# A change to a kernel

A Trainium2 kernel in raw Bass. Each change is traced through the code before it is run; then its result is given, and at the end why.

## The inputs

From the reference program:

~~~python
kernel_name = 'mk_cond_seq_d2_seqx_r4_374a93'
~~~

The reference program's inputs, by name, type and shape:

~~~text
x: float32 [16, 256, 256]
cond_1024: float32 [16, 256]
mask_BxS_bf0: bool [16, 256]
L0_cond_Wqkv: float32 [256, 768]
L0_cond_Wproj: float32 [256, 256]
L0_cond_bproj: float32 [256]
L0_cond_W1: float32 [256, 1024]
L0_cond_b1: float32 [1024]
L0_cond_W2: float32 [1024, 256]
L0_cond_b2: float32 [256]
L0_cond_g1: float32 [256]
L0_cond_be1: float32 [256]
L0_cond_g2: float32 [256]
L0_cond_be2: float32 [256]
L0_cond_Wada: float32 [256, 1536]
L0_cond_bada: float32 [1536]
L1_cond_w_adaln1: float32 [512, 256]
L1_cond_b_adaln1: float32 [512]
L1_cond_w_adaln2: float32 [512, 256]
L1_cond_b_adaln2: float32 [512]
L1_cond_wq: float32 [256, 256]
L1_cond_bq: float32 [256]
L1_cond_wk: float32 [256, 256]
L1_cond_bk: float32 [256]
L1_cond_wv: float32 [256, 256]
L1_cond_bv: float32 [256]
L1_cond_wo: float32 [256, 256]
L1_cond_bo: float32 [256]
L1_cond_w1: float32 [1024, 256]
L1_cond_b1: float32 [1024]
L1_cond_w2: float32 [256, 1024]
L1_cond_b2: float32 [256]
~~~

## The kernel

This version passes the check below. Parts that the changes do not touch are left out, as marked.

~~~python
import concourse.bass as bass
from concourse import mybir
from contextlib import ExitStack
LAYERS, B, T, D = 2, 16, 256, 256
H, HD = 16, 16
F = 4 * D
P = 128
NF, NM, NT = D // P, F // P, T // P
EPS = 1e-5
SCALE = HD ** -0.5
BIG = -1e30
GROUP = 4
NG = H // GROUP
SLOTS = H // 2
SBUFS = 4
LAG = 6
ROW_MASK, ROW_MAX, ROWS = 3 * HD, 3 * HD + 1, 3 * HD + 3
COLS, _at = {}, 0
# ... lines 19 to 21 left out
    COLS[_name] = (_at, _n)
    _at += _n
NCOLS = _at
A1, B1, G1, GB1, A2, B2, G2, GB2 = range(8)
class Step:
    def __init__(self, const, reg=None, stride=0):
        self.const, self.reg, self.stride = const, reg, stride
    def __sub__(self, k):
        return Step(self.const - k, self.reg, self.stride)
    def within(self, n):
        return self.reg is not None or 0 <= self.const < n
    def mod(self, m):
        return self.const % m
    def half(self):
        return Step(self.const // 2, self.reg, self.stride // 2)
    def count(self, each, plus=0):
        v = self.const * each + plus
        if self.reg is not None:
            return self.reg * (self.stride * each) + v
        return v if v > 0 else None
def wait(eng, sem, value):
    if value is not None:
        eng.wait_ge(sem, value)
# ... lines 45 to 49 left out
    last = n + stages - 1
    first = stages - 1
# ... lines 52 to 58 left out
        yield Step(t)
def head_place(h):
# ... lines 61 to 67 stand in the diff
    with ExitStack() as ctx:
        def sb(name, shape, dt=fp32):
            return ctx.enter_context(nc.sbuf_tensor(name, shape, dt))
        def bank(name):
            return ctx.enter_context(nc.psum_tensor(name, [P, 512], fp32))
# ... lines 73 to 96 stand in the diff
        probs = sb("probs", [P, 8, 512])
        stats = sb("stats", [P, 2, NT, 6])
# ... lines 99 to 125 stand in the diff
        half_power = sb("half_power", [P, CT])
        q_dram = nc.dram_tensor("q_dram", (2, 2, P, NF * T), fp32, kind="Internal").ap()
        k_dram = nc.dram_tensor("k_dram", (2, 2, P, NF * T), fp32, kind="Internal").ap()
        mask_dram = nc.dram_tensor("mask_dram", (B, T), fp32, kind="Internal").ap()
        s_bank = [bank(f"s_bank{i}") for i in range(2)]
        st_bank = [bank(f"st_bank{i}") for i in range(2)]
        o_bank = [bank(f"o_bank{i}") for i in range(2)]
        g_bank = [bank(f"g_bank{i}") for i in range(2)]
# ... lines 134 to 139 stand in the diff
        vones_set = sem("vones_set")
        chain = sem("chain")
        expneg = sem("expneg")
        silu_ready = sem("silu_ready")
        mods_ready = sem("mods_ready")
        setup_done = sem("setup_done")
        maskf_ready = sem("maskf_ready")
        mask_stored = sem("mask_stored")
# ... lines 148 to 151 left out
        m_shifted = sem("m_shifted")
        mv_ready = sem("mv_ready")
# ... lines 154 to 159 stand in the diff
        v_ready = sem("v_ready")
        q_hi = sem("q_hi")
        k_hi = sem("k_hi")
        q_lo = sem("q_lo")
        k_lo = sem("k_lo")
        v_copied = sem("v_copied")
        q_stored = sem("q_stored")
# ... lines 167 to 176 left out
        negmaxT_copied = sem("negmaxT_copied")
        st_ready = sem("st_ready")
        exp_done = sem("exp_done")
        pv_done = sem("pv_done")
        o_copied = sem("o_copied")
        oT_ready = sem("oT_ready")
# ... lines 183 to 189 stand in the diff
        x_added = sem("x_added")
        m_stats = sem("m_stats")
        m_mv = sem("m_mv")
# ... lines 193 to 201 stand in the diff
        m_added = sem("m_added")
# ... lines 203 to 209 stand in the diff
        def xrows(b, tiles, first=0):
            at = b.count(NT * D, first * D)
            return x_sb[:, bass.ds(0 if at is None else at, tiles * D)]
        def in_layer(layer, b):
# ... lines 214 to 222 stand in the diff
            for i in range(4):
# ... lines 224 to 246 stand in the diff
                c, a = t - 3, t - 1
                if c.within(B):
# ... lines 249 to 254 left out
                if a.within(B):
# ... lines 256 to 273 left out
                    for half in (0, 1):
# ... lines 275 to 277 left out
                        sp.dma_start(dst[0:HD], src[0]).then_inc(stack_loaded[par], 16)
                        sp.dma_start(dst[HD:3 * HD], src).then_inc(stack_loaded[par], 16)
# ... lines 280 to 285 left out
                                .then_inc(mask_loaded[par], 16)
            for layer in range(LAYERS):
# ... lines 288 to 296 stand in the diff
                             x_sb[:, bass.ds(i * (CT * D), CT * D)].rearrange("p (t d) -> p t d", d=D))\
                    .then_inc(out_stored, 16)
            sp.wait_ge(out_stored, 16 * NCH)
        @block.tensor
        def _(pe):
            mm, transpose = nc.tensor.matmul, nc.tensor.transpose
            pe.wait_ge(vec_loaded, 16 * VEC_LOADS)
# ... lines 304 to 328 stand in the diff
                which = USES[at][1]
                for back in range(1, 6 * len(USES)):
                    ago, pos = divmod(at - back, len(USES))
                    user, its, behind, emptied, each = USES[pos]
                    when = t - (behind - ago)
                    if its == which and when.within(B):
                        g = in_layer(layer, when)
                        pe.wait_ge(emptied, g.count(each, 1 if user == "oT0" else each))
                        return g_bank[which]
                return g_bank[which]
# ... lines 339 to 387 left out
            def step(layer, t):
                a, b, c, d = t - 1, t - 2, t - 3, t - 4
                ga, gb, gc, gd = (in_layer(layer, s) for s in (a, b, c, d))
                for s in range(H):
# ... lines 392 to 405 left out
                    if s == 1 and c.within(B):
                        pe.wait_ge(negmax_ready, gc.count(1, 1))
                        bank = take(layer, t, "negmaxT")
                        for i in range(NT):
                            src = negmax[:, gc.mod(2), i].bitcast(fp32).rearrange("p a b s -> p (a b s)")
                            last = transpose(bank[0:32, i * P:(i + 1) * P], src, ident[:])
                        last.then_inc(negmaxT_ready, 1)
# ... lines 413 to 433 stand in the diff
                            pe.wait_ge(o_copied, gd.count(NG, NG))
                        bank = take(layer, t, f"oT{i}")
# ... lines 436 to 438 left out
                        last.then_inc(oT_ready, 1)
                    if s == 10 and c.within(B):
                        attend(layer, gc, 0)
                    if s == 11 and d.within(B):
                        pe.wait_ge(attn_ready, gd.count(2, 2))
                        bank = take(layer, t, "attnT")
                        for f in range(NF):
                            for i in range(NT):
                                last = transpose(bank[:, f * T + i * P:f * T + (i + 1) * P],
# ... lines 448 to 459 stand in the diff
                    if s == 15 and d.within(B):
                        pe.wait_ge(y_copied, gd.count(1, 1))
                        bank = take(layer, t, "yT")
                        for i in range(NT):
                            for f in range(NF):
# ... lines 465 to 476 stand in the diff
                ga, gb, gc = (s - (-NCH * layer) for s in (a, b, c))
# ... lines 478 to 484 stand in the diff
                        last.then_inc(m_xT, 1)
                for m in range(NM):
                    if m == NM // 2 and c.within(NCH):
                        pe.wait_ge(m_ycopied, gc.count(2, 2))
                        for i in range(2):
                            wait(pe, m_added, gc.count(2))
# ... lines 491 to 495 left out
                            last.then_inc(m_yT, 1)
                    if b.within(NCH):
# ... lines 498 to 521 stand in the diff
        @block.scalar
# ... lines 523 to 531 stand in the diff
                ga, gc, gd = (in_layer(layer, s) for s in (a, c, d))
                def exponentials(g, h):
                    act.wait_ge(st_ready, g.count(H, h + 1))
                    wait(act, pv_done, g.count(NG, h // GROUP - 1))
# ... lines 536 to 538 left out
                def outputs(g, r):
                    act.wait_ge(pv_done, g.count(NG, r + 1))
                    if r == 0:
                        wait(act, oT_ready, g.count(2, -2))
                    activation(o_sb[:, g.mod(2), r, :], o_bank[r % 2][:, 0:T], ACT.Copy).then_inc(o_copied, 1)
                def high(ready, done, stored, bank, split, first):
                    act.wait_ge(ready, ga.count(1, 1))
                    wait(act, stored, ga.count(16))
                    if layer == 0:
                        activation(split[:, 0], bank[:].rearrange("p (f n) -> p f n", f=NF), ACT.Copy)\
                            .then_inc(done, 1)
                    else:
                        for f in range(NF):
                            last = activation(split[:, 0, f], bank[:, f * T:(f + 1) * T], ACT.Identity,
                                              bias=cols[:, cq + first + f:cq + first + f + 1])
                        last.then_inc(done, 1)
                for s in range(H):
                    if s < LAG and d.within(B):
                        exponentials(gd, s + H - LAG)
                    if s >= LAG and c.within(B):
                        exponentials(gc, s - LAG)
# ... lines 560 to 597 stand in the diff
                        for f in range(NF):
                            last = activation(y_sb[:, f], g_bank[0][:, f * T:(f + 1) * T], ACT.Identity,
                                              scale=tab(layer, G1, f, d), bias=tab(layer, GB1, f, d))
                        last.then_inc(y_copied, 1)
                    if s == 14 and c.within(B):
                        outputs(gc, 1)
            def mlp_step(layer, t):
                a, b = t, t - 1
                ga, gb = (s - (-NCH * layer) for s in (a, b))
                def modulate(dst, src, f, scale, shift, chunk):
                    for k in range(2):
                        batch = Step(chunk.const * 2 + k, chunk.reg, chunk.stride * 2)
# ... lines 610 to 637 stand in the diff
                for t in steps(act, NCH, 3, 2):
                    mlp_step(layer, t)
        @block.vector
        def _(dve):
            v = nc.vector
            links = [0]
            def link(ins):
# ... lines 645 to 660 stand in the diff
                assert have == n
# ... lines 662 to 670 stand in the diff
            for first, ka, kb, kg, kgb, g, be, bias in ((0, A1, B1, G1, GB1, "g1", "be1", "bproj"),
                                                        (3, A2, B2, G2, GB2, "g2", "be2", "b2_0")):
# ... lines 673 to 712 left out
            def step(layer, t):
                n, a, b, d = t, t - 1, t - 2, t - 4
                gn, ga, gb, gd = (in_layer(layer, s) for s in (n, a, b, d))
                for s in range(H):
                    if b.within(B):
                        if s == 0:
                            wait(dve, negmax_ready, gb.count(1, -1))
                        dve.wait_ge(s_ready, gb.count(H, s + 1))
# ... lines 721 to 724 left out
                        else:
# ... lines 726 to 734 stand in the diff
                            dve.wait_ge(x_loaded[n.const // 4], 16)
                        elif layer == 0 and n.const == 4:
# ... lines 737 to 740 left out
                    if s == 12 and n.within(B):
                        wait(dve, xT_ready, gn.count(1, -1))
# ... lines 743 to 776 left out
                if d.within(B):
                    dve.wait_ge(yT_ready, gd.count(1, 1))
# ... lines 779 to 786 stand in the diff
                    statistics(rows, CT, stats_m[:, ga.mod(2)], mv_m[:, ga.mod(2)], m_stats, m_mv, ga,
                               (m_xn, ga.count(1, -1)))
# ... lines 789 to 794 stand in the diff
                        dve.wait_ge(m_yT, gc.count(2, i + 1))
                        rows = xrows(b, 2, 2 * i)
                        v.tensor_tensor(rows, g_bank[i][:], rows, ALU.add).then_inc(m_added, 1)
# ... lines 798 to 807 stand in the diff
        def _(pool):
            g_ = nc.gpsimd
            g_.memset(half_power[:], -0.5).then_inc(power_set, 1)
            pool.wait_ge(power_set, 1)
            def inverse_deviation(dst, var, tiles, shifted, g, done):
                g_.tensor_scalar(dst, var, EPS, 1.0, ALU.add, ALU.mult).then_inc(shifted, 1)
# ... lines 814 to 820 stand in the diff
            def mlp_step(layer, t):
                if t.within(NCH):
                    g = t - (-NCH * layer)
                    wait_apart(pool, m_mv, g.count(1, 1), pool_passed)
# ... lines 825 to 831 stand in the diff
                for t in steps(pool, NCH, 3, 2):
                    mlp_step(layer, t)
def kernel(**inputs):
# ... lines 835 to 838 left out
    def rows(w):
        return np.ascontiguousarray(w.reshape(-1, P, w.shape[1]).transpose(1, 0, 2))
    def columns(v):
        return v.reshape(-1, P).T
    order = np.array([((4 * t + i) * 2 + par) * HD + d
                      for t in range(NF) for par in range(2) for d in range(HD) for i in range(4)])
    wqkv0 = a["L0_cond_Wqkv"]
    q0, k0, v0 = wqkv0[:, 0:D], wqkv0[:, D:2 * D], wqkv0[:, 2 * D:]
    q1, k1, v1 = a["L1_cond_wq"].T, a["L1_cond_wk"].T, a["L1_cond_wv"].T
# ... lines 848 to 853 left out
    mask_words[:, :, 0] = a["mask_BxS_bf0"].view(np.uint8)
    arrays = {
# ... lines 856 to 864 stand in the diff
        "ada1_in": rows(np.concatenate([a["L1_cond_w_adaln1"].T, a["L1_cond_w_adaln2"].T], axis=1)),
# ... lines 866 to 879 left out
~~~

## The check

Each version is built for the chip and then run in the instruction-level simulator with its race detector on. The run must end, and the outputs must be finite and agree with the reference within bounds. A version can fail by a data race, a semaphore race, a deadlock, NaN or inf, wrong values, a read of memory that it has not written, or a refusal by the build. The simulator fills memory that was never written with NaN and refuses most reads of bytes that still belong to an earlier tile. The race detector takes semaphore waits and drains, with what follows from them, as order. Queue order serves between TensorE's matmuls and transposes, except in the row-tile case below; on another engine it does not order a compute instruction's write after an earlier compute instruction's read, whatever the distance. It also counts as data races, when nothing orders them, two engines on one PSUM bank and 32-partition quadrant, reads included; two matmuls from different row tiles of one tiling mode into one bank and quadrant; and two Pool instructions in which different Q7 cores both read or both write the same 16 partitions, the cores being counted from each operand's start partition. A wait on an engine's compute instruction covers its earlier compute instructions. Most reads of SBUF or PSUM bytes last written under another tensor's name are refused, padding included.

## Change 1, to the kernel above

~~~diff
--- before.py
+++ after.py
@@ -61,7 +61,7 @@
     pair, parity = h // 2, h % 2
     tile, i = pair // 4, pair % 4
     return 64 * parity, i * NF + tile
-def build(nc, x_in, cond_in, mask_in, wqkv_in, wproj_in, w1_in, w2_in, ada0_in, ada1_in, cols_in, ident_in,
+def build(nc, x_in, cond_in, mask_in, wa_in, w1_in, w2_in, ada0_in, ada1_in, cols_in, ident_in,
           tri_in, out):
     fp32, f32r, bf16 = mybir.dt.float32, mybir.dt.float32r, mybir.dt.bfloat16
     ALU, ACT, AX = mybir.AluOpType, mybir.ActivationFunctionType, mybir.AxisListType
@@ -73,24 +73,14 @@
         def sem(name):
             return ctx.enter_context(nc.semaphore(name))
         x_sb = sb("x_sb", [P, B * NT * D])
-        wqkv = sb("wqkv", [P, LAYERS, NF, 3 * D])
-        wproj = sb("wproj", [P, LAYERS, NF, D])
-        w1 = sb("w1", [P, NF, F])
-        w2 = sb("w2", [P, NM, D])
+        wa = sb("wa", [P, 2, NF, 4 * D], f32r)
+        wm_raw = sb("wm_raw", [P, NF * F + NM * D])
         cols = sb("cols", [P, NCOLS])
         ident = sb("ident", [P, P])
         ident16 = sb("ident16", [P, P], bf16)
-        tri = sb("tri", [P, P])
         tri16 = sb("tri16", [P, P], bf16)
-        cond = sb("cond", [P, NF, B])
-        silu = sb("silu", [P, NF, B])
-        sig = sb("sig", [P, NF, B])
-        mod0 = sb("mod0", [P, 6 * NF, B])
-        mod1 = sb("mod1", [P, 4 * NF, B])
         bfold = sb("bfold", [P, NF])
         table = [sb(f"table{l}", [P, 8 * NF * B]) for l in range(LAYERS)]
-        mask_int = sb("mask_int", [B, T], mybir.dt.int32)
-        maskf = sb("maskf", [B, T], f32r)
         q_stack = sb("q_stack", [P, SBUFS, SLOTS, T], f32r)
         k_stack = sb("k_stack", [P, SBUFS, SLOTS, T], f32r)
         v_sb = sb("v_sb", [P, SBUFS, NT, H, 32])
@@ -99,27 +89,47 @@
         mv = sb("mv", [P, 2, NT, 2])
         rstd = sb("rstd", [P, 2, NT])
         xn = sb("xn", [P, 2, NT, D])
-        xmT = sb("xmT", [P, 2, NF, T])
-        q_split = sb("q_split", [P, 2, NF, T], f32r)
-        k_split = sb("k_split", [P, 2, NF, T], f32r)
+        xm_full = sb("xm_full", [P, NF, T])
+        xmT = sb("xmT", [P, 2, 2, NF, T], f32r)
+        qk_split = sb("qk_split", [P, 2, 2, NF, T], f32r)
+        q_split, k_split = qk_split[:, 0], qk_split[:, 1]
         maxima = sb("maxima", [P, 2, H, 3])
         negmax = sb("negmax", [P, 2, NT, 2, 2, SLOTS], f32r)
         negmaxT = sb("negmaxT", [32, 2, T], f32r)
         o_sb = sb("o_sb", [P, 2, NG, T])
         rsum = sb("rsum", [P, 2, H])
         attn = sb("attn", [P, 2, NT, D])
-        attnT = sb("attnT", [P, NF, T])
+        attnT = sb("attnT", [P, 2, NF, T], f32r)
         y_sb = sb("y_sb", [P, NF, T])
-        ada0 = probs[:].rearrange("p a n -> p (a n)")[:, 0:NF * 6 * D].rearrange("p (f n) -> p f n", f=NF)
-        ada1 = o_sb[:].rearrange("p a g n -> p (a g n)").rearrange("p (f n) -> p f n", f=NF)
-        hT = probs
         CH = 2 * T
         CT = CH // P
-        xn_m = o_sb[:].rearrange("p a g n -> p (a g n)").rearrange("p (a t n) -> p a t n", a=2, t=CT)
-        xmT_m = v_sb[:].rearrange("p a t h n -> p (a t h n)")[:, 0:2 * NF * CH]\
-            .rearrange("p (a f n) -> p a f n", a=2, f=NF)
-        y_m = v_sb[:].rearrange("p a t h n -> p (a t h n)")[:, 2 * NF * CH:4 * NF * CH]\
-            .rearrange("p (a f n) -> p a f n", a=2, f=NF)
+        v_flat = v_sb[:].rearrange("p a t h n -> p (a t h n)")
+        o_flat = o_sb[:].rearrange("p a g n -> p (a g n)")
+        maskf = attnT[0:B, 0, 0]
+        attn_flat = attn[:].rearrange("p a t n -> p (a t n)")
+        at = 0
+        def in_attn(kinds):
+            nonlocal at
+            at += kinds * B
+            return attn_flat[:, at - kinds * B:at].rearrange("p (j b) -> p j b", b=B)
+        cond, silu, sig, mod0, mod1 = (in_attn(n) for n in (NF, NF, NF, 6 * NF, 4 * NF))
+        tri = attn_flat[:, at:at + P]
+        mask_int = attn_flat[0:B, at + P:at + P + T].bitcast(mybir.dt.int32)
+        ada0 = wm_raw[:, 0:NF * 6 * D].rearrange("p (f n) -> p f n", f=NF)
+        ada1 = probs[:].rearrange("p a n -> p (a n)")[:, 0:NF * 4 * D].rearrange("p (f n) -> p f n", f=NF)
+        wa_raw = [w[:, 0:NF * 4 * D].rearrange("p (f n) -> p f n", f=NF) for w in (o_flat, v_flat)]
+        wo_raw = y_sb[:]
+        w1_raw = wm_raw[:, 0:NF * F].rearrange("p (f n) -> p f n", f=NF)
+        w2_raw = wm_raw[:, NF * F:].rearrange("p (m n) -> p m n", m=NM)
+        q_flat = q_stack[:].rearrange("p a s n -> p (a s n)")
+        w1 = q_flat[:, 0:2 * NF * F].rearrange("p (a f n) -> p a f n", a=2, f=NF)
+        w2 = q_flat[:, 2 * NF * F:].rearrange("p (a m n) -> p a m n", a=2, m=NM)
+        hT = k_stack[:].rearrange("p a s n -> p (a s n)").rearrange("p (a m n) -> p a m n", a=2, m=NM)
+        h_full = probs[:, 0:2]
+        xm_full_m = probs[:, 2:4]
+        y_m = probs[:, 4:8].rearrange("p (a f) n -> p a f n", a=2)
+        xn_m = o_flat.rearrange("p (a t n) -> p a t n", a=2, t=CT)
+        xmT_m = qk_split[:].rearrange("p c a f n -> p (c a f n)").rearrange("p (a f n) -> p a f n", a=2, f=NF)
         stats_m = sb("stats_m", [P, 2, CT, 6])
         mv_m = sb("mv_m", [P, 2, CT, 2])
         rstd_m = sb("rstd_m", [P, 2, CT])
@@ -134,6 +144,10 @@
         vec_loaded = sem("vec_loaded")
         x_loaded = [sem(f"x_loaded{i}") for i in range(4)]
         wa_loaded = sem("wa_loaded")
+        wo_loaded = sem("wo_loaded")
+        wa_split = sem("wa_split")
+        wa_high, w_high = sem("wa_high"), sem("w_high")
+        w_split = sem("w_split")
         wm_loaded = sem("wm_loaded")
         ones_set = sem("ones_set")
         rows_set = sem("rows_set")
@@ -154,6 +168,7 @@
         rstd_ready = sem("rstd_ready")
         xn_ready = sem("xn_ready")
         xT_ready = sem("xT_ready")
+        xm_high = sem("xm_high")
         xmT_ready = sem("xmT_ready")
         q_ready = sem("q_ready")
         k_ready = sem("k_ready")
@@ -183,7 +198,8 @@
         rsum_ready = sem("rsum_ready")
         attn_ready = sem("attn_ready")
         attnT_ready = sem("attnT_ready")
-        attnT_copied = sem("attnT_copied")
+        attnT_hi = sem("attnT_hi")
+        attnT_lo = sem("attnT_lo")
         proj_ready = sem("proj_ready")
         y_copied = sem("y_copied")
         yT_ready = sem("yT_ready")
@@ -193,9 +209,12 @@
         m_rstd = sem("m_rstd")
         m_xn = sem("m_xn")
         m_xT = sem("m_xT")
+        m_xhigh = sem("m_xhigh")
         m_xmT = sem("m_xmT")
         m_h = sem("m_h")
         m_gelu = sem("m_gelu")
+        m_hhigh = sem("m_hhigh")
+        m_hT = sem("m_hT")
         m_y = sem("m_y")
         m_ycopied = sem("m_ycopied")
         m_yT = sem("m_yT")
@@ -203,7 +222,7 @@
         out_stored = sem("out_stored")
         block = ctx.enter_context(nc.Block())
         NCH = B * T // CH
-        VEC_LOADS, STACK_LOADS = 8, 8
+        VEC_LOADS, STACK_LOADS = 7, 8
         def tab(layer, kind, f, b):
             at = b.count(1, (kind * NF + f) * B)
             return table[layer][:, bass.ds(0 if at is None else at, 1)]
@@ -214,9 +233,8 @@
             return b - (-B * layer)
         @block.sync
         def _(sp):
-            for dst, src in [(ident[:], ident_in), (cols[:], cols_in), (cond[:], cond_in), (mask_int[:], mask_in),
-                             (tri[:], tri_in), (ada0[:, 0], ada0_in[:, 0]), (ada0[:, 1], ada0_in[:, 1]),
-                             (ada1, ada1_in)]:
+            for dst, src in [(ident[:], ident_in), (cols[:], cols_in), (cond, cond_in), (mask_int, mask_in),
+                             (tri, tri_in), (ada0, ada0_in), (ada1, ada1_in)]:
                 sp.dma_start(dst, src).then_inc(vec_loaded, 16)
             n = B * NT // 4
             xt = x_in.rearrange("(t p) d -> p t d", p=P)
@@ -224,23 +242,23 @@
                 sp.dma_start(x_sb[:, i * n * D:(i + 1) * n * D].rearrange("p (t d) -> p t d", d=D),
                              xt[:, i * n:(i + 1) * n, :]).then_inc(x_loaded[i], 16)
                 if i == 0:
-                    for l in range(LAYERS):
-                        sp.dma_start(wqkv[:, l], wqkv_in[l]).then_inc(wa_loaded, 16)
-                        sp.dma_start(wproj[:, l], wproj_in[l]).then_inc(wa_loaded, 16)
-            sp.wait_ge(ones_set, 2)
-            ones = q_split[:].rearrange("p a f n -> p (a f n)").bitcast(fp32)
-            zeros = k_split[:].rearrange("p a f n -> p (a f n)").bitcast(fp32)
-            for p in (0, 64):
-                qs = q_stack[:].rearrange("p a s n -> p (a s n)").bitcast(fp32)
-                ks = k_stack[:].rearrange("p a s n -> p (a s n)").bitcast(fp32)
-                sp.dma_start(qs[p + ROW_MASK:p + ROW_MASK + 1, :], ones[0:8, :]).then_inc(rows_set, 16)
-                sp.dma_start(ks[p + ROW_MAX:p + ROW_MAX + 2, :], ones[0:16, :]).then_inc(rows_set, 16)
-                sp.dma_start(ks[p + ROW_MASK:p + ROW_MASK + 1, :], zeros[0:8, :]).then_inc(rows_set, 16)
+                    sp.dma_start(wa_raw[0], wa_in[0]).then_inc(wa_loaded, 16)
+                    sp.dma_start(wo_raw, wa_in[1][:, :, 3 * D:]).then_inc(wo_loaded, 16)
+            def constant_rows(layer):
+                sp.wait_ge(ones_set, 2 * (layer + 1))
+                ones, zeros = (x.rearrange("p a f n -> p (a f n)").bitcast(fp32) for x in (q_split, k_split))
+                for p in (0, 64):
+                    qs, ks = (x[:].rearrange("p a s n -> p (a s n)").bitcast(fp32) for x in (q_stack, k_stack))
+                    sp.dma_start(qs[p + ROW_MASK:p + ROW_MASK + 1, :], ones[0:8, :]).then_inc(rows_set, 16)
+                    sp.dma_start(ks[p + ROW_MAX:p + ROW_MAX + 2, :], ones[0:16, :]).then_inc(rows_set, 16)
+                    sp.dma_start(ks[p + ROW_MASK:p + ROW_MASK + 1, :], zeros[0:8, :]).then_inc(rows_set, 16)
+            constant_rows(0)
             sp.wait_ge(maskf_ready, 1)
-            sp.dma_start(mask_dram, maskf[:].bitcast(fp32)).then_inc(mask_stored, 16)
-            sp.dma_start(w1[:], w1_in[0]).then_inc(wm_loaded, 16)
-            sp.dma_start(w2[:], w2_in[0]).then_inc(wm_loaded, 16)
+            sp.dma_start(mask_dram, maskf.bitcast(fp32)).then_inc(mask_stored, 16)
             sp.wait_ge(mask_stored, 16)
+            sp.wait_ge(mods_ready, 1)
+            sp.dma_start(w1_raw, w1_in[0]).then_inc(wm_loaded, 16)
+            sp.dma_start(w2_raw, w2_in[0]).then_inc(wm_loaded, 16)
             def when(sem, value):
                 wait_apart(sp, sem, value, sp_passed)
             def step(layer, t):
@@ -288,9 +306,12 @@
                 for t in steps(sp, B, 5, 4):
                     step(layer, t)
                 if layer == 0:
-                    sp.wait_ge(m_y, 2 * NCH)
-                    sp.dma_start(w1[:], w1_in[1]).then_inc(wm_loaded, 16)
-                    sp.dma_start(w2[:], w2_in[1]).then_inc(wm_loaded, 16)
+                    sp.wait_ge(pv_done, NG * B)
+                    sp.dma_start(wa_raw[1], wa_in[1]).then_inc(wa_loaded, 16)
+                    sp.wait_ge(w_split, 2 * NM)
+                    sp.dma_start(w1_raw, w1_in[1]).then_inc(wm_loaded, 16)
+                    sp.dma_start(w2_raw, w2_in[1]).then_inc(wm_loaded, 16)
+                    constant_rows(1)
             with sp.Fori(0, NCH) as i:
                 when(m_added, i * 2 + (2 * NCH + 2))
                 sp.dma_start(out.rearrange("(c t p) d -> p c t d", p=P, t=CT)[:, bass.ds(i, 1)].squeeze(1),
@@ -304,25 +325,29 @@
             pe.wait_ge(silu_ready, 1)
             for j in range(6 * NF):
                 for f in range(NF):
-                    mm(g_bank[0][:, j * B:(j + 1) * B], ada0[:, f, j * P:(j + 1) * P], silu[:, f, :],
+                    mm(g_bank[0][:, j * B:(j + 1) * B], ada0[:, f, j * P:(j + 1) * P], silu[:, f],
                        start=(f == 0), stop=(f == NF - 1))
             for j in range(4 * NF):
                 for f in range(NF):
-                    mm(g_bank[1][:, j * B:(j + 1) * B], ada1[:, f, j * P:(j + 1) * P], cond[:, f, :],
+                    mm(g_bank[1][:, j * B:(j + 1) * B], ada1[:, f, j * P:(j + 1) * P], cond[:, f],
                        start=(f == 0), stop=(f == NF - 1))
-            pe.wait_ge(wa_loaded, 16 * 2 * LAYERS)
+            pe.wait_ge(wo_loaded, 16)
             c0 = COLS["bv"][0]
             for m in range(NF):
                 for f in range(NF):
-                    last = mm(o_bank[0][:, m:m + 1], wproj[:, 1, f, m * P:(m + 1) * P], cols[:, c0 + f:c0 + f + 1],
+                    last = mm(o_bank[0][:, m:m + 1], wo_raw[:, f, m * P:(m + 1) * P], cols[:, c0 + f:c0 + f + 1],
                               start=(f == 0), stop=(f == NF - 1))
             last.then_inc(mods_ready, 1)
             pe.wait_ge(setup_done, 1)
-            pe.wait_ge(rows_set, 96)
-            pe.wait_ge(vones_set, 1)
-            USES = [("xT", 0, 1, xmT_ready, 1), ("negmaxT", 1, 3, negmaxT_copied, 1), ("q", 0, 1, q_lo, 1),
+            TERMS = [(0, 0), (1, 0), (0, 1)]
+            def product(dst, weights, rows, f, tiles):
+                for n, (i, j) in enumerate(TERMS):
+                    last = mm(dst, weights[i], rows[j], start=(f == 0 and n == 0),
+                              stop=(f == tiles - 1 and n == len(TERMS) - 1))
+                return last
+            USES = [("xT", 0, 1, xm_high, 1), ("negmaxT", 1, 3, negmaxT_copied, 1), ("q", 0, 1, q_lo, 1),
                     ("k", 1, 1, k_lo, 1), ("v", 0, 1, v_copied, 1), ("oT0", 1, 4, attn_ready, 2),
-                    ("oT1", 0, 4, attn_ready, 2), ("attnT", 1, 4, attnT_copied, 1), ("proj", 0, 4, y_copied, 1),
+                    ("oT1", 0, 4, attn_ready, 2), ("attnT", 1, 4, attnT_lo, 1), ("proj", 0, 4, y_copied, 1),
                     ("yT", 1, 4, x_added, 1)]
             def take(layer, t, name):
                 at = [u[0] for u in USES].index(name)
@@ -413,21 +438,23 @@
                     if s == 2:
                         if d.within(B):
                             attend(layer, gd, 2)
-                        if a.within(B):
-                            pe.wait_ge(xmT_ready, ga.count(1, 1))
-                            project(layer, take(layer, t, "q"), ga, 0).then_inc(q_ready, 1)
-                    if s == 4 and a.within(B):
-                        project(layer, take(layer, t, "k"), ga, D).then_inc(k_ready, 1)
+                    if s == 3 and a.within(B):
+                        pe.wait_ge(xmT_ready, ga.count(1, 1))
+                        pe.wait_ge(wa_split, layer + 1)
+                        project(take(layer, t, "q"), ga, 0).then_inc(q_ready, 1)
+                    if s == 5 and a.within(B):
+                        project(take(layer, t, "k"), ga, D).then_inc(k_ready, 1)
                     if s == 6:
                         if d.within(B):
                             attend(layer, gd, 3)
-                        if a.within(B):
-                            bank = take(layer, t, "v")
-                            for i in range(NT):
-                                for f in range(NF):
-                                    last = mm(bank[:, i * D:(i + 1) * D], xmT[:, ga.mod(2), f, i * P:(i + 1) * P],
-                                              wqkv[:, layer, f, 2 * D:3 * D], start=(f == 0), stop=(f == NF - 1))
-                            last.then_inc(v_ready, 1)
+                    if s == 7 and a.within(B):
+                        bank = take(layer, t, "v")
+                        for i in range(NT):
+                            for f in range(NF):
+                                last = product(bank[:, i * D:(i + 1) * D],
+                                               [xmT[:, ga.mod(2), e, f, i * P:(i + 1) * P] for e in range(2)],
+                                               [wa[:, e, f, 2 * D:3 * D] for e in range(2)], f, NF)
+                        last.then_inc(v_ready, 1)
                     if s in (8, 9) and d.within(B):
                         i = s - 8
                         if i == 0:
@@ -448,12 +475,13 @@
                                                  attn[:, gd.mod(2), i, f * P:(f + 1) * P], ident[:])
                         last.then_inc(attnT_ready, 1)
                     if s == 13 and d.within(B):
-                        pe.wait_ge(attnT_copied, gd.count(1, 1))
+                        pe.wait_ge(attnT_lo, gd.count(1, 1))
                         bank = take(layer, t, "proj")
                         for m in range(NF):
+                            at = 3 * D + m * P
                             for f in range(NF):
-                                last = mm(bank[:, m * T:(m + 1) * T], wproj[:, layer, f, m * P:(m + 1) * P],
-                                          attnT[:, f, :], start=(f == 0), stop=(f == NF - 1))
+                                last = product(bank[:, m * T:(m + 1) * T], [wa[:, e, f, at:at + P] for e in range(2)],
+                                               [attnT[:, e, f, :] for e in range(2)], f, NF)
                         last.then_inc(proj_ready, 1)
                     if s == 14 and c.within(B):
                         attend(layer, gc, 1)
@@ -465,12 +493,12 @@
                                 last = transpose(bank[:, i * D + f * P:i * D + (f + 1) * P],
                                                  y_sb[:, f, i * P:(i + 1) * P], ident[:])
                         last.then_inc(yT_ready, 1)
-            def project(layer, bank, g, first):
+            def project(bank, g, first):
                 for m in range(NF):
+                    at = first + m * P
                     for f in range(NF):
-                        last = mm(bank[:, m * T:(m + 1) * T],
-                                  wqkv[:, layer, f, first + m * P:first + (m + 1) * P],
-                                  xmT[:, g.mod(2), f, :], start=(f == 0), stop=(f == NF - 1))
+                        last = product(bank[:, m * T:(m + 1) * T], [wa[:, e, f, at:at + P] for e in range(2)],
+                                       [xmT[:, g.mod(2), e, f, :] for e in range(2)], f, NF)
                 return last
             def mlp_step(layer, t):
                 a, b, c = t, t - 1, t - 2
@@ -478,7 +506,7 @@
                 if a.within(NCH):
                     pe.wait_ge(m_xn, ga.count(1, 1))
                     for f in range(NF):
-                        wait(pe, m_xmT, ga.count(2, f - 1))
+                        wait(pe, m_xhigh, ga.count(2, f - 1))
                         for i in range(CT):
                             last = transpose(s_bank[f][:, i * P:(i + 1) * P],
                                              xn_m[:, ga.mod(2), i, f * P:(f + 1) * P], ident[:])
@@ -498,24 +526,29 @@
                         if m == 0:
                             pe.wait_ge(m_xmT, gb.count(2, 2))
                         wait(pe, m_gelu, gb.count(NM, m - 1))
+                        if b.reg is None and b.const == 0:
+                            pe.wait_ge(w_split, 2 * NM * layer + m + 1)
                         for f in range(NF):
-                            last = mm(st_bank[m % 2][:, :], w1[:, f, m * P:(m + 1) * P], xmT_m[:, gb.mod(2), f, :],
-                                      start=(f == 0), stop=(f == NF - 1))
+                            last = product(st_bank[m % 2][:, :], [w1[:, e, f, m * P:(m + 1) * P] for e in range(2)],
+                                           [xmT_m[:, e, f, :] for e in range(2)], f, NF)
                         last.then_inc(m_h, 1)
                 if b.within(NCH):
                     for o in range(NF):
                         wait(pe, m_ycopied, gb.count(2, o - 1))
                         for m in range(NM):
                             if o == 0:
-                                pe.wait_ge(m_gelu, gb.count(NM, m + 1))
-                            last = mm(o_bank[o][:, :], w2[:, m, o * P:(o + 1) * P], hT[:, m, :],
-                                      start=(m == 0), stop=(m == NM - 1))
+                                pe.wait_ge(m_hT, gb.count(NM, m + 1))
+                                if b.reg is None and b.const == 0:
+                                    pe.wait_ge(w_split, 2 * NM * layer + NM + m + 1)
+                            last = product(o_bank[o][:, :], [w2[:, e, m, o * P:(o + 1) * P] for e in range(2)],
+                                           [hT[:, e, m, :] for e in range(2)], m, NM)
                         last.then_inc(m_y, 1)
             for layer in range(LAYERS):
+                pe.wait_ge(rows_set, 96 * (layer + 1))
+                pe.wait_ge(vones_set, layer + 1)
                 for t in steps(pe, B, 5, 4):
                     step(layer, t)
                 pe.wait_ge(x_added, B * (layer + 1))
-                pe.wait_ge(wm_loaded, 32 * (layer + 1))
                 for t in steps(pe, NCH, 3, 2):
                     mlp_step(layer, t)
                 pe.wait_ge(m_added, 2 * NCH * (layer + 1))
@@ -523,9 +556,9 @@
         def _(act):
             activation = nc.scalar.activation
             act.wait_ge(vec_loaded, 16 * VEC_LOADS)
-            activation(sig[:], cond[:], ACT.Exp, scale=-1.0).then_inc(expneg, 1)
+            activation(sig, cond, ACT.Exp, scale=-1.0).then_inc(expneg, 1)
             act.wait_ge(setup_done, 1)
-            act.wait_ge(rows_set, 96)
+            act.wait_ge(mask_stored, 16)
             cq = COLS["bqk"][0]
             def step(layer, t):
                 a, c, d = t - 1, t - 3, t - 4
@@ -560,38 +593,38 @@
                     if s == 0 and a.within(B):
                         act.wait_ge(xT_ready, ga.count(1, 1))
                         wait(act, v_ready, ga.count(1, -1))
-                        for f in range(NF):
-                            last = activation(xmT[:, ga.mod(2), f], g_bank[0][:, f * T:(f + 1) * T], ACT.Identity,
-                                              scale=tab(layer, A1, f, a), bias=tab(layer, B1, f, a))
-                        last.then_inc(xmT_ready, 1)
+                        wait(act, xmT_ready, ga.count(1))
+                        for dst in (xm_full, xmT[:, ga.mod(2), 0]):
+                            for f in range(NF):
+                                last = activation(dst[:, f], g_bank[0][:, f * T:(f + 1) * T], ACT.Identity,
+                                                  scale=tab(layer, A1, f, a), bias=tab(layer, B1, f, a))
+                        last.then_inc(xm_high, 1)
                     if s == 1 and c.within(B):
                         act.wait_ge(negmaxT_ready, gc.count(1, 1))
                         wait(act, max_loaded[gc.mod(2)], gc.half().count(32))
                         activation(negmaxT[:, gc.mod(2), :], g_bank[1][0:32, 0:T], ACT.Copy)\
                             .then_inc(negmaxT_copied, 1)
-                    if s == 2:
-                        if d.within(B):
-                            outputs(gd, 2)
-                        if a.within(B):
-                            high(q_ready, q_hi, q_stored, g_bank[0], q_split, 0)
-                    if s == 4 and a.within(B):
+                    if s == 2 and d.within(B):
+                        outputs(gd, 2)
+                    if s == 3 and a.within(B):
+                        high(q_ready, q_hi, q_stored, g_bank[0], q_split, 0)
+                    if s == 5 and a.within(B):
                         high(k_ready, k_hi, k_stored, g_bank[1], k_split, NF)
-                    if s == 6:
-                        if d.within(B):
-                            outputs(gd, 3)
-                        if a.within(B):
-                            act.wait_ge(v_ready, ga.count(1, 1))
-                            wait(act, pv_done, ga.count(NG, NG - SBUFS * NG))
-                            activation(v_sb[:, ga.mod(SBUFS), :, :, 0:HD],
-                                       g_bank[0][:].rearrange("p (i h d) -> p i h d", i=NT, h=H), ACT.Copy)\
-                                .then_inc(v_copied, 1)
+                    if s == 6 and d.within(B):
+                        outputs(gd, 3)
+                    if s == 7 and a.within(B):
+                        act.wait_ge(v_ready, ga.count(1, 1))
+                        wait(act, pv_done, ga.count(NG, NG - SBUFS * NG))
+                        activation(v_sb[:, ga.mod(SBUFS), :, :, 0:HD],
+                                   g_bank[0][:].rearrange("p (i h d) -> p i h d", i=NT, h=H), ACT.Copy)\
+                            .then_inc(v_copied, 1)
                     if s == 10 and c.within(B):
                         outputs(gc, 0)
                     if s == 11 and d.within(B):
                         act.wait_ge(attnT_ready, gd.count(1, 1))
                         wait(act, proj_ready, gd.count(1))
-                        activation(attnT[:], g_bank[1][:].rearrange("p (f n) -> p f n", f=NF), ACT.Copy)\
-                            .then_inc(attnT_copied, 1)
+                        activation(attnT[:, 0], g_bank[1][:].rearrange("p (f n) -> p f n", f=NF), ACT.Copy)\
+                            .then_inc(attnT_hi, 1)
                     if s == 13 and d.within(B):
                         act.wait_ge(proj_ready, gd.count(1, 1))
                         wait(act, yT_ready, gd.count(1))
@@ -610,28 +643,33 @@
                         last = activation(dst[:, k * T:(k + 1) * T], src[:, k * T:(k + 1) * T], ACT.Identity,
                                           scale=tab(layer, scale, f, batch), bias=tab(layer, shift, f, batch))
                     return last
+                if b.within(NCH):
+                    cb = COLS[f"b1_{layer}"][0]
+                    for m in range(NM):
+                        act.wait_ge(m_h, gb.count(NM, m + 1))
+                        wait(act, m_hT, gb.count(NM, m - 1))
+                        activation(h_full[:, m % 2], st_bank[m % 2][:, :], ACT.Gelu, bias=cols[:, cb + m:cb + m + 1])\
+                            .then_inc(m_gelu, 1)
                 if a.within(NCH):
                     for f in range(NF):
                         act.wait_ge(m_xT, ga.count(2, f + 1))
                         if f == 0:
-                            wait(act, m_h, ga.count(NM, -NM))
-                        modulate(xmT_m[:, ga.mod(2), f], s_bank[f], f, A2, B2, a).then_inc(m_xmT, 1)
+                            wait(act, m_h, ga.count(NM))
+                        wait(act, m_xmT, ga.count(2, f - 1))
+                        modulate(xm_full_m[:, f], s_bank[f], f, A2, B2, a)
+                        modulate(xmT_m[:, 0, f], s_bank[f], f, A2, B2, a).then_inc(m_xhigh, 1)
                 if b.within(NCH):
-                    cb = COLS[f"b1_{layer}"][0]
-                    wait(act, m_y, gb.count(2))
-                    for m in range(NM):
-                        act.wait_ge(m_h, gb.count(NM, m + 1))
-                        activation(hT[:, m, :], st_bank[m % 2][:, :], ACT.Gelu, bias=cols[:, cb + m:cb + m + 1])\
-                            .then_inc(m_gelu, 1)
                     for f in range(NF):
                         act.wait_ge(m_y, gb.count(2, f + 1))
                         if f == 0:
                             wait(act, m_yT, gb.count(2, -2))
                         modulate(y_m[:, gb.mod(2), f], o_bank[f], f, G2, GB2, b).then_inc(m_ycopied, 1)
             for layer in range(LAYERS):
+                act.wait_ge(rows_set, 96 * (layer + 1))
                 if layer:
                     act.wait_ge(m_yT, 2 * NCH * layer)
                     act.wait_ge(vones_set, layer + 1)
+                    act.wait_ge(m_hT, NM * NCH * layer)
                 for t in steps(act, B, 5, 4):
                     step(layer, t)
                 act.wait_ge(x_added, B * (layer + 1))
@@ -645,16 +683,34 @@
                 links[0] += 1
                 ins.then_inc(chain, 1)
                 dve.wait_ge(chain, links[0])
-            v.memset(q_split[:].bitcast(fp32), 1.0).then_inc(ones_set, 1)
-            v.memset(k_split[:].bitcast(fp32), 0.0).then_inc(ones_set, 1)
+            def ones_and_zeros():
+                v.memset(q_split.bitcast(fp32), 1.0).then_inc(ones_set, 1)
+                v.memset(k_split.bitcast(fp32), 0.0).then_inc(ones_set, 1)
+            def split(dst, src, high, last_high, low):
+                v.tensor_copy(dst[0], src).then_inc(high, 1)
+                dve.wait_ge(high, last_high)
+                v.tensor_tensor(dst[1], src, dst[0], ALU.subtract).then_inc(low, 1)
+            def split_attention_weights(layer):
+                dve.wait_ge(wa_loaded, 16 * (layer + 1))
+                split([wa[:, e] for e in range(2)], wa_raw[layer], wa_high, layer + 1, wa_split)
+            def split_mlp_weights(layer):
+                n = 2 * NM * layer
+                dve.wait_ge(wm_loaded, 32 * (layer + 1))
+                for m in range(NM):
+                    at = slice(m * P, (m + 1) * P)
+                    split([w1[:, e, :, at] for e in range(2)], w1_raw[:, :, at], w_high, n + m + 1, w_split)
+                for m in range(NM):
+                    split([w2[:, e, m] for e in range(2)], w2_raw[:, m], w_high, n + NM + m + 1, w_split)
+            ones_and_zeros()
+            split_attention_weights(0)
             dve.wait_ge(vec_loaded, 16 * VEC_LOADS)
             v.tensor_copy(ident16[:], ident[:])
-            v.tensor_copy(tri16[:], tri[:])
-            v.tensor_scalar(maskf[:], mask_int[:], BIG, None, ALU.mult).then_inc(maskf_ready, 1)
+            v.tensor_copy(tri16[:], tri)
+            v.tensor_scalar(maskf, mask_int, BIG, None, ALU.mult).then_inc(maskf_ready, 1)
             dve.wait_ge(expneg, 1)
-            link(v.tensor_scalar(sig[:], sig[:], 1.0, None, ALU.add))
-            link(v.reciprocal(sig[:], sig[:]))
-            v.tensor_tensor(silu[:], sig[:], cond[:], ALU.mult).then_inc(silu_ready, 1)
+            link(v.tensor_scalar(sig, sig, 1.0, None, ALU.add))
+            link(v.reciprocal(sig, sig))
+            v.tensor_tensor(silu, sig, cond, ALU.mult).then_inc(silu_ready, 1)
             dve.wait_ge(mods_ready, 1)
             def col(name, n):
                 first, have = COLS[name]
@@ -662,9 +718,9 @@
                 return cols[:, first:first + n].unsqueeze(2).to_broadcast((P, n, B))
             def kind(layer, k):
                 return table[layer][:, k * NF * B:(k + 1) * NF * B].rearrange("p (f b) -> p f b", f=NF)
-            link(v.tensor_tensor(mod0[:], g_bank[0][:, 0:6 * NF * B].rearrange("p (j b) -> p j b", b=B),
+            link(v.tensor_tensor(mod0, g_bank[0][:, 0:6 * NF * B].rearrange("p (j b) -> p j b", b=B),
                                  col("bada", 6 * NF), ALU.add))
-            link(v.tensor_tensor(mod1[:], g_bank[1][:, 0:4 * NF * B].rearrange("p (j b) -> p j b", b=B),
+            link(v.tensor_tensor(mod1, g_bank[1][:, 0:4 * NF * B].rearrange("p (j b) -> p j b", b=B),
                                  col("bada1", 4 * NF), ALU.add))
             c0 = COLS["bo"][0]
             link(v.tensor_tensor(bfold[:], o_bank[0][:, 0:NF], cols[:, c0:c0 + NF], ALU.add))
@@ -726,9 +782,13 @@
                             v.reduce_max(maxima[:, gb.mod(2), s, 0:2],
                                          s_bank[s % 2][:].rearrange("p (i n) -> p i n", n=T), AX.X)\
                                 .then_inc(max_done, 1)
-                    if s == 2 and a.within(B):
+                    if s == 3 and a.within(B):
                         low(layer, ga, q_hi, q_lo, g_bank[0], q_split, 0)
-                    if s == 4 and a.within(B):
+                    if s == 11 and d.within(B):
+                        dve.wait_ge(attnT_hi, gd.count(1, 1))
+                        v.tensor_tensor(attnT[:, 1], g_bank[1][:].rearrange("p (f n) -> p f n", f=NF), attnT[:, 0],
+                                        ALU.subtract).then_inc(attnT_lo, 1)
+                    if s == 5 and a.within(B):
                         low(layer, ga, k_hi, k_lo, g_bank[1], k_split, NF)
                     if s == 10 and n.within(B):
                         if n.reg is None:
@@ -779,8 +839,8 @@
                     rows = xrows(d, NT)
                     v.tensor_tensor(rows, g_bank[1][:], rows, ALU.add).then_inc(x_added, 1)
             def mlp_step(layer, t):
-                a, c = t, t - 2
-                ga, gc = (s - (-NCH * layer) for s in (a, c))
+                a, h, c = t, t - 1, t - 2
+                ga, gh, gc = (s - (-NCH * layer) for s in (a, h, c))
                 if a.within(NCH):
                     b = Step(a.const * 2, a.reg, a.stride * 2)
                     rows = xrows(b, CT)
@@ -789,6 +849,23 @@
                     wait(dve, m_xT, ga.count(2, -2))
                     normalise(rows, CT, xn_m[:, ga.mod(2)], mv_m[:, ga.mod(2)], rstd_m[:, ga.mod(2)], m_rstd, m_xn,
                               ga)
+                if t.const == 0 and t.reg is None:
+                    split_mlp_weights(layer)
+                    if layer == 0:
+                        split_attention_weights(1)
+                if h.within(NCH):
+                    for m in range(NM):
+                        dve.wait_ge(m_gelu, gh.count(NM, m + 1))
+                        if m == 0:
+                            wait(dve, m_y, gh.count(2))
+                        v.tensor_copy(hT[:, 0, m], h_full[:, m % 2]).then_inc(m_hhigh, 1)
+                        dve.wait_ge(m_hhigh, gh.count(NM, m + 1))
+                        v.tensor_tensor(hT[:, 1, m], h_full[:, m % 2], hT[:, 0, m], ALU.subtract).then_inc(m_hT, 1)
+                if a.within(NCH):
+                    for f in range(NF):
+                        dve.wait_ge(m_xhigh, ga.count(2, f + 1))
+                        v.tensor_tensor(xmT_m[:, 1, f], xm_full_m[:, f], xmT_m[:, 0, f], ALU.subtract)\
+                            .then_inc(m_xmT, 1)
                 if c.within(NCH):
                     b = Step(c.const * 2, c.reg, c.stride * 2)
                     for i in range(2):
@@ -798,10 +875,11 @@
             for layer in range(LAYERS):
                 if layer:
                     dve.wait_ge(m_added, 2 * NCH * layer)
+                    ones_and_zeros()
                 for t in steps(dve, B, 5, 4):
                     step(layer, t)
                 dve.wait_ge(x_added, B * (layer + 1))
-                dve.wait_ge(oT_ready, 2 * B * (layer + 1))
+                dve.wait_ge(st_ready, B * H * (layer + 1))
                 for t in steps(dve, NCH, 3, 2):
                     mlp_step(layer, t)
         @block.gpsimd
@@ -814,7 +892,12 @@
                 pool.wait_ge(shifted, g.count(1, 1))
                 g_.tensor_tensor(dst, dst, half_power[:, 0:tiles], ALU.pow).then_inc(done, 1)
             def step(layer, t):
-                n, gn = t, in_layer(layer, t)
+                n, a = t, t - 1
+                gn, ga = in_layer(layer, n), in_layer(layer, a)
+                if a.within(B):
+                    pool.wait_ge(xm_high, ga.count(1, 1))
+                    g_.tensor_tensor(xmT[:, ga.mod(2), 1], xm_full[:], xmT[:, ga.mod(2), 0], ALU.subtract)\
+                        .then_inc(xmT_ready, 1)
                 if n.within(B):
                     wait_apart(pool, mv_ready, gn.count(1, 1), pool_passed)
                     inverse_deviation(rstd[:, gn.mod(2)], mv[:, gn.mod(2), :, 1], NT, var_shifted, gn, rstd_ready)
@@ -825,7 +908,7 @@
                     inverse_deviation(rstd_m[:, g.mod(2)], mv_m[:, g.mod(2), :, 1], CT, m_shifted, g, m_rstd)
             for layer in range(LAYERS):
                 if layer:
-                    pool.wait_ge(m_yT, 2 * NCH * layer)
+                    pool.wait_ge(wa_split, 2)
                 g_.memset(v_sb[:, :, :, :, HD:32], 1.0).then_inc(vones_set, 1)
                 for t in steps(pool, B, 5, 4):
                     step(layer, t)
@@ -856,9 +939,8 @@
         "x_in": a["x"].reshape(B * T, D),
         "cond_in": rows(a["cond_1024"].T),
         "mask_in": mask_words.view(np.int32)[:, :, 0],
-        "wqkv_in": np.stack([rows(np.concatenate([q0[:, order], k0[:, order], v0], axis=1)),
-                             rows(np.concatenate([q1[:, order], k1[:, order], v1], axis=1))]),
-        "wproj_in": np.stack([rows(a["L0_cond_Wproj"]), rows(a["L1_cond_wo"].T)]),
+        "wa_in": np.stack([rows(np.concatenate([q0[:, order], k0[:, order], v0, a["L0_cond_Wproj"]], axis=1)),
+                           rows(np.concatenate([q1[:, order], k1[:, order], v1, a["L1_cond_wo"].T], axis=1))]),
         "w1_in": np.stack([rows(a["L0_cond_W1"]), rows(a["L1_cond_w1"].T)]),
         "w2_in": np.stack([rows(a["L0_cond_W2"]), rows(a["L1_cond_w2"].T)]),
         "ada0_in": rows(a["L0_cond_Wada"]),
~~~

### Trace

**Step 1. The hunks.**
- `build` takes `wa_in`. SBUF tensors become `wa` (f32r hi/lo) and `wm_raw`. `xmT` and `attnT` gain a hi/lo dim; `xm_full` and `qk_split` are new. `cond`, `silu`, `sig`, `mod0`, `mod1`, `tri`, `mask_int` move into `attn`, and `maskf` into `attnT`.
- MLP views: `w1`/`w2` in `q_stack`, `hT` in `k_stack`, `h_full`/`xm_full_m`/`y_m` in `probs`, `xn_m` in `o_sb`, `xmT_m` in `qk_split`.
- New semaphores: `wo_loaded`, `wa_split`, `wa_high`, `w_high`, `w_split`, `xm_high`, `attnT_hi/lo`, `m_xhigh`, `m_hhigh`, `m_hT`. `VEC_LOADS` is 7.
- SP: new loads, `constant_rows(layer)`, a layer 1 reload.
- PE: three-term `product`; q, k, v at s = 3, 5, 7; new waits.
- ACT: two modulations per tile, gelu before the modulation.
- DVE: splits of weights, `attnT`, `h`, MLP `xmT`. Pool: low part of `xmT`.
- Host: `wa_in` stacks four matrices.

**Step 2. Sizes.** `attn` has 2·2·256 = 1024 floats. The aliases take 26·16 = 416, then 128, then 256, so 800. `o_flat` has 2048 = 2·1024. `wm_raw` has 4096 against `ada0` 3072. `q_flat` is 8192 = 4096 + 4096, and `hT` is 2·8·512 = 8192. `qk_split` is 2048, as `xmT_m` needs. Every view fits.

**Step 3. Space, in bytes per partition.** `x_sb` 32768, `wa` and `wm_raw` 32768, stacks 65536, `v_sb` and `probs` 32768: 163840. `xn` 4096, `xm_full` 2048, `xmT` 8192, `qk_split` 8192, `negmaxT` 2048, `o_sb` 8192, `attn` 4096, `attnT` 4096, `y_sb` 2048: 43008, giving 206848. Tables 2048, identities and `tri16` 1024, `maxima` 384, `negmax` 512, the rest about 600, and `cols` about 240 (its list is left out): about 211650. The Trainium skill's SBUF page gives about 208 KiB usable, 212992. It fits by roughly 1 KiB.

**Step 4. Startup.** Seven DMAs match `VEC_LOADS`. Does a weight load overwrite `ada0` early? SP does `sp.wait_ge(mods_ready, 1)` before `w1_raw`, and that increment follows all PE reads. `wo_raw` lies in `y_sb`; ACT writes it after `setup_done`, which follows DVE's wait on `mods_ready`. `wa_raw[0]` lies in `o_sb`; DVE reads it before `setup_done`. `maskf` is stored before ACT writes `attnT[:, 0]`, by `act.wait_ge(mask_stored, 16)`. DVE's later writes to `attn` need `oT_ready`, whose `o_copied` came from ACT after `setup_done`, so its own setup reads are ordered too.

**Step 5. `xmT` in a step.** ACT for batch 0 writes `xm_full`, then `xmT[:, 0, 0]`, and `xm_high` becomes 1. Pool waits 1, writes `xmT[:, 0, 1]`, and `xmT_ready` is 1. For batch 5, ACT needs `xmT_ready >= 5`, so `xm_full` is free, and `v_ready >= 4`, so batch 3's matmuls on slot 1 are over. Bank 0 goes to q after `xm_high`, once ACT has done both reads. Pool's operands are all SBUF, starting at partition 0, so its cores stay on their own partitions.

**Step 6. Circular wait around Pool?** Pool at t waits on `xm_high` for t-1, then on `mv_ready` for t. ACT's s == 0 needs only `xT_ready` and earlier counts. DVE's need of `rstd_ready` for t comes later. No cycle.

**Step 7. `attnT`.** ACT reads bank 1 and signals `attnT_hi`; DVE waits for it, then reads the same bank, so the two reads do not collide. The bank is released by `attnT_lo`. Rewriting waits on `proj_ready >= gd`, and proj had waited on `attnT_lo`. DVE waits for `attnT_hi` at s == 11; PE's transpose there needs `attn_ready`. The place where DVE increments `attn_ready` is left out. If it were later than this block the kernel would hang; the printed lines do not show that, so this stays a risk.

**Step 8. q, k, v shift.** PE does q at 3, ACT `high` at 3, DVE `low` at 3; k is 5, 5, 5; v is 7 and 7. The order in `USES` still holds: negmaxT 1, q 3, k 5, v 7, oT0 8. v takes bank 0 after `q_lo`, and oT0 takes bank 1 after `k_lo`, issued at 5.

**Step 9. MLP entry.** Are the stacks free when DVE writes `w1`, `w2` and `hT`? `dve.wait_ge(st_ready, B * H * (layer + 1))` covers the last matmuls reading them, 256 then 512, and the score matmuls before those. The removed `oT_ready` wait guarded `o_sb`; DVE's own last `x_added` lies behind `yT_ready`, hence behind the oT transposes. `qk_split`: the last q/k DMAs completed before the stack loads that the scores used, and ACT waits `x_added`. `probs` is past its last `pv_done`.

**Step 10. MLP by hand.** t = 0: PE transposes chunk 0, ACT writes full and high, DVE splits the weights and then writes low, `m_xmT` = 2. t = 1: PE h(0, m) waits `w_split >= m+1`; gelu m waits `m_hT >= m-1`, so `h_full[m%2]` is free. DVE writes hi, waits `m_hhigh`, writes lo. PE's second product needs `m_hT`. ACT's chunk 1 modulation waits `m_h >= 8`, all reads of the single `xmT_m`, and ACT has already issued every gelu, so no cycle. It also waits `m_xmT >= 2 + f - 1`, which frees `xm_full_m[f]`. t = 5: `hT` is rewritten after `m_y >= 8`, four chunks done. Last trip: the c transposes wait on `m_ycopied` from the previous ACT step.

**Step 11. Layer change.** `wa_raw[1]` in `v_sb` is loaded after `pv_done` 64. DVE rewrites `wa` after all layer 0 projections, behind its own `x_added`. Pool's memset of `v_sb` waits `wa_split` 2, and ACT's v copy waits `vones_set` 2. SP reloads `wm_raw` after `w_split` 16, DVE's last read. DVE refills ones and zeros after `m_added` 16; SP rebuilds the constant rows after `ones_set` 4; ACT and PE wait `rows_set` 192. DVE needs `wa_loaded` 32, which SP issues without needing the MLP. ACT's `m_hT` 64 covers DVE's reads of `h_full` and, later in its steps, must also cover `xm_full_m`: the last low part was written before the last h loop. It does.

**Step 12. Values.** `TERMS` gives hi·hi, lo·hi, hi·lo, with `start` only on f = 0, n = 0 and `stop` on the last. Matmul operands are both f32r, and every output row is at most 512 floats. Column `at = 3 * D + m * P` matches the fourth matrix on the host. The dropped lo·lo term is tiny.

**Step 13. Weighing.** No printed line gives a fault. The riskiest new access is the weights in `q_stack`, closed by DVE's `st_ready` wait on entry and, on return, by SP's wait for `ones_set` 4, which DVE raises after `m_added` 16. What remains is the left-out place of `attn_ready` and the narrow space margin. The forecast is a pass.

Verdict before the run: it passes the check (chance of passing: 77 in 100).

### Result

The version passed the check.

## Why change 1 passed

A near version deadlocked:

~~~text
DeadlockException: Deadlock detected!
simulate(): machine quiescent with 17 timeline(s) still parked — deadlock:
  core 0 I-10581: parked on SemWait { wait: SyncWait { sync_type: semaphore, id: 177, ant_name: Some("m_xhigh"), wait_mode: sem_ge_imm, wait_value: Some(3), wait_reg: None }, receive_overhead_ns: 7 }
  core 0 I-12306: parked on SemWait { wait: SyncWait { sync_type: semaphore, id: 173, ant_name: Some("m_mv"), wait_mode: sem_ge_reg, wait_value: None, wait_reg: Some("Pool_tmp_12303") }, receive_overhead_ns: 8 }
[cut]
~~~

From that version to this one:

~~~diff
--- before.py
+++ after.py
@@ -644,4 +644,11 @@
                                           scale=tab(layer, scale, f, batch), bias=tab(layer, shift, f, batch))
                     return last
+                if b.within(NCH):
+                    cb = COLS[f"b1_{layer}"][0]
+                    for m in range(NM):
+                        act.wait_ge(m_h, gb.count(NM, m + 1))
+                        wait(act, m_hT, gb.count(NM, m - 1))
+                        activation(h_full[:, m % 2], st_bank[m % 2][:, :], ACT.Gelu, bias=cols[:, cb + m:cb + m + 1])\
+                            .then_inc(m_gelu, 1)
                 if a.within(NCH):
                     for f in range(NF):
@@ -653,10 +660,4 @@
                         modulate(xmT_m[:, 0, f], s_bank[f], f, A2, B2, a).then_inc(m_xhigh, 1)
                 if b.within(NCH):
-                    cb = COLS[f"b1_{layer}"][0]
-                    for m in range(NM):
-                        act.wait_ge(m_h, gb.count(NM, m + 1))
-                        wait(act, m_hT, gb.count(NM, m - 1))
-                        activation(h_full[:, m % 2], st_bank[m % 2][:, :], ACT.Gelu, bias=cols[:, cb + m:cb + m + 1])\
-                            .then_inc(m_gelu, 1)
                     for f in range(NF):
                         act.wait_ge(m_y, gb.count(2, f + 1))
@@ -849,8 +850,4 @@
                     normalise(rows, CT, xn_m[:, ga.mod(2)], mv_m[:, ga.mod(2)], rstd_m[:, ga.mod(2)], m_rstd, m_xn,
                               ga)
-                    for f in range(NF):
-                        dve.wait_ge(m_xhigh, ga.count(2, f + 1))
-                        v.tensor_tensor(xmT_m[:, 1, f], xm_full_m[:, f], xmT_m[:, 0, f], ALU.subtract)\
-                            .then_inc(m_xmT, 1)
                 if t.const == 0 and t.reg is None:
                     split_mlp_weights(layer)
@@ -865,4 +862,9 @@
                         dve.wait_ge(m_hhigh, gh.count(NM, m + 1))
                         v.tensor_tensor(hT[:, 1, m], h_full[:, m % 2], hT[:, 0, m], ALU.subtract).then_inc(m_hT, 1)
+                if a.within(NCH):
+                    for f in range(NF):
+                        dve.wait_ge(m_xhigh, ga.count(2, f + 1))
+                        v.tensor_tensor(xmT_m[:, 1, f], xm_full_m[:, f], xmT_m[:, 0, f], ALU.subtract)\
+                            .then_inc(m_xmT, 1)
                 if c.within(NCH):
                     b = Step(c.const * 2, c.reg, c.stride * 2)
~~~

The easiest break is the single-buffered `xmT_m`. Before modulating chunk 1, ACT must pass `wait(act, m_h, ga.count(NM))`, which is `m_h` 8, so all of chunk 0's first products must be done. PE gets there only if it passes `wait(pe, m_gelu, gb.count(NM, m - 1))`, and gelu m needs `m_hT` m-1 from DVE. The passing code therefore puts ACT's gelu loop before the modulation, and DVE's `hT` loop before its `m_xhigh` wait.

The near version had both the other way round. At t = 1 ACT waits for `m_h` 8 with no gelu issued, while PE stops before m = 2, at `m_h` 2, needing `m_gelu` 1. DVE waits for `ga.count(2, f + 1)` with ga = 1 and f = 0. That is 3, the value in the message's parked `m_xhigh` wait, so that wait is likely DVE's in that trip. The parked `m_mv` wait carries a Pool register and is likely a consequence.

By the code, moving ACT alone would not be enough (not run). Gelu 2 needs `m_hT` 1, which would sit behind DVE's wait, so PE would stop at `m_h` 4. The rule that decides comes from the code: each engine takes its waits in program order, and these waits closed a circle.

On a chip. No chip run of this version is shown, and a pass in the simulator leaves that open.

The trace in hindsight. Step 10 decided it: "ACT has already issued every gelu, so no cycle" is the property the near version lacked. It did not name the matching DVE order, the `hT` loop before the `m_xhigh` wait, which is needed too. Recounted: 163840 + 43008 = 206848 bytes; `m_hT` 8·8 = 64; `m_y` 2·4 = 8 at t = 5. Step 7 rested on the left-out increment of `attn_ready` and step 3 on the left-out `cols` list. The pass settles, for the checker, that neither hangs nor overflows.

To carry over. When a double buffer becomes a single one and its refill waits for all readers, check on every engine in that loop that the work those readers need is issued before the refill's wait and before any wait on the refill's result.
